# A change to a kernel

A Trainium2 kernel in raw Bass. Each change is traced through the code before it is run; then its result is given, and at the end why.

## The inputs

From the reference program:

~~~python
kernel_name = 'mk_decoder_postln_d1_seqx_r4_22f595'
~~~

The reference program's inputs, by name, type and shape:

~~~text
x: float32 [8, 256, 256]
ctx_768: float32 [8, 77, 192]
L0_attn_W_qkv: float32 [256, 768]
L0_attn_W_out: float32 [256, 256]
L0_xattn_Wq: float32 [256, 256]
L0_xattn_bq: float32 [256]
L0_xattn_Wk: float32 [192, 256]
L0_xattn_bk: float32 [256]
L0_xattn_Wv: float32 [192, 256]
L0_xattn_bv: float32 [256]
L0_ffn_expert_sel: float32 [32, 256]
L0_ffn_keys: float32 [32, 256, 128]
L0_ffn_values: float32 [32, 128, 256]
~~~

## The kernel

This version passes the check below. Parts that the changes do not touch are left out, as marked.

~~~python
from contextlib import ExitStack
import concourse.bass as bass
from concourse import mybir
F32 = mybir.dt.float32
BF16 = mybir.dt.bfloat16
I32 = mybir.dt.int32
U32 = mybir.dt.uint32
ALU = mybir.AluOpType
ACT = mybir.ActivationFunctionType
AX = mybir.AxisListType
P = 128
NEG = -1.0e30
MAGIC = 12582912.0
LN_EPS = 1e-5
def decoder_layer(nc, x, ctx_in, w_qkv, w_out, wq, bq, wk, bk, wv, bv, expert_sel, keys, values, out, rows_dram, parts_dram):
    B, S, D = x.shape
    LK, TXT = ctx_in.shape[1:]
    NE, _, ES = keys.shape
    TOPK, HEADS, DH, WIN = 4, 16, 16, 64
    DC = D // P
    TB = S // P
    NT = B * TB
    PAIRS = HEADS // 2
    HC = HEADS // DC
    GP = PAIRS // DC
    NQ = S // WIN
    NG = NQ * DC
# ... lines 28 to 30 left out
    ROW = D + 2
# ... lines 32 to 37 left out
    with ExitStack() as stack:
        def sb(name, shape, dt=F32):
            return stack.enter_context(nc.sbuf_tensor(name, shape, dt))
        def ps(name):
            return stack.enter_context(nc.psum_tensor(name, [P, 512], F32))
        def sem(name):
            return stack.enter_context(nc.semaphore(name))
# ... lines 45 to 53 left out
        row_id = sb("row_id", [P, TB, TOPK], I32)
        eps_col = sb("eps_col", [P, 1])
# ... lines 56 to 58 left out
        wq_sb = sb("wq_sb", [P, DC, D])
        wk_sb = sb("wk_sb", [P, D])
        wk2_sb = sb("wk2_sb", [TXT2, D])
        wv_sb = sb("wv_sb", [P, D])
        wv2_sb = sb("wv2_sb", [TXT2, D])
        bq_sb = sb("bq_sb", [P, DC])
        bk_sb = sb("bk_sb", [P, DC])
        bv_sb = sb("bv_sb", [LK, D])
        sel_rows = sb("sel_rows", [NE, D])
        sel_t = sb("sel_t", [P, DC, NE])
        keys_sb = sb("keys_sb", [P, NE, DC, ES])
# ... lines 70 to 79 left out
        qx = sb("qx", [P, DC * NQ, HC, WIN])
        kt = sb("kt", [P, DC, S])
        vw = sb("vw", [P, 3, PAIRS, VC])
# ... lines 83 to 88 left out
        r1 = sb("r1", [P, TB, D])
        x1 = sb("x1", [P, TB, D])
# ... lines 91 to 102 left out
        p2 = sb("p2", [P, TB, LK])
        p2t = sb("p2t", [LK, TB, P])
        r2 = sb("r2", [P, TB, D])
        xs = sb("xs", [P, TB, TOPK, ROW])
        x2t = sb("x2t", [P, DC, S])
# ... lines 108 to 110 left out
        top_v = sb("top_v", [P, TB, 8])
        top_i = sb("top_i", [P, TB, 8], U32)
        top_f = sb("top_f", [P, TB, TOPK])
        onehot = sb("onehot", [P, TB * TOPK, NE])
        picked = sb("picked", [P, TB, NE], BF16)
        so_far = sb("so_far", [P, NE], BF16)
        place = sb("place", [P, TB, NE])
        prod = sb("prod", [P, TB * TOPK, NE])
        slot_f = sb("slot_f", [P, TB * TOPK])
        slot = sb("slot", [P, TB * TOPK], U32)
        x2_all = sb("x2_all", [P, NT, D])
        bank_s = [ps(f"bank_s{i}") for i in range(SG)]
        bank_t = ps("bank_t")
        bank_o = ps("bank_o")
        bank_m = [ps(f"bank_m{i}") for i in range(3)]
        JOBS = ["xt", "q", "k", "v", "at", "op", "x2t", "x1t", "lg", "cq", "rk", "cs", "p2t", "co"]
        LATE = {**{j: 0 for j in ("xt", "q", "k", "v")},
                **{j: 1 for j in ("at", "op", "x1t", "cq", "cs", "p2t", "co")},
                **{j: 2 for j in ("x2t", "lg", "rk")}}
        job_bank = {j: bank_m[n % 3] for n, j in enumerate(JOBS)}
        done = {j: sem("pe_" + j) for j in JOBS}
        freed = {j: sem("free_" + j) for j in JOBS}
        wqkv_in = [sem(f"wqkv_in{i}") for i in range(3)]
        ctx_loaded = sem("ctx_loaded")
        weights_in = sem("weights_in")
# ... lines 136 to 143 left out
        slot_step = sem("slot_step")
        ln3_step = sem("ln3_step")
        stats_done = sem("stats_done")
# ... lines 147 to 170 left out
        x2_kept = sem("x2_kept")
# ... lines 172 to 174 left out
        slots_done = sem("slots_done")
        scattered = sem("scattered")
        pads_in = sem("pads_in")
        out_in = sem("out_in")
# ... lines 179 to 190 stand in the diff
        tile_at = sb("tile_at", [P, NE])
        ended = sb("ended", [P, NE])
        its_expert = sb("its_expert", [P, NE])
        tile_row = sb("tile_row", [P, NE])
# ... lines 195 to 197 left out
        row_tab = sb("row_tab", [1, NTILES], I32)
        exp_tab = sb("exp_tab", [1, NTILES], I32)
# ... lines 200 to 209 left out
        h_ready = sem("h_ready")
        y_done = sem("y_done")
        y_copied = sem("y_copied")
        y_sent = [sem(f"y_sent{i}") for i in range(RING)]
# ... lines 214 to 230 stand in the diff
            if not isinstance(n, int) or n > 0:
                eng.wait_ge(s, n)
            if not isinstance(n, int):
                eng.sem_inc(passed[eng_name(eng)], 1)
        def eng_name(eng):
            return str(eng.engine)
        def bank_free(eng, job, b):
# ... lines 238 to 240 left out
            w(eng, freed[last], min(count, B) if isinstance(b, int) else count)
        class Steps:
            def __init__(self, eng, s, per):
                self.eng, self.sem, self.per = eng, s, per
            def begin(self, b):
                self.base, self.n = b * self.per, 0
            def link(self, ins):
                self.n += 1
                ins.then_inc(self.sem, 1)
                self.eng.wait_ge(self.sem, self.base + self.n)
            def end(self):
                assert self.n == self.per, (self.n, self.per)
# ... lines 253 to 262 left out
        def _(sp):
            def x_of(b):
                return x[bass.ds(b, 1)].rearrange("a (t p) d -> p (a t) d", p=P)
            sp.dma_start(xf[:], x_of(0)).then_inc(xf_in, 16)
            for i in range(3):
                sp.dma_start(wqkv_sb[:, :, i * D:i * D + D], w_qkv[:, i * D:i * D + D].rearrange("(c p) n -> p c n", p=P))\
# ... lines 269 to 287 stand in the diff
                for j in range(HC):
                    sp.dma_start(qx[DH * j:DH * j + DH, :, j, :],
                                 qt[DH * j:DH * j + DH, :, :].rearrange("p c (n q) -> p (c n) q", q=WIN)).then_inc(qx_in[j // 2], 16)
# ... lines 291 to 293 left out
            def next_x(b):
                w(sp, done["xt"], b)
                sp.dma_start(xf[:], x_of(b)).then_inc(xf_in, 16)
            def next_residual(b):
                w(sp, freed["op"], b)
# ... lines 299 to 305 stand in the diff
                for c in range(DC):
                    sp.dma_start(keys_sb[:, e, c, :], keys[e, c * P:c * P + P, :].rearrange("e p f -> p e f"))\
                        .then_inc(experts_in, 16)
                sp.dma_start(values_sb[:, e, :], values[e].rearrange("e f v -> f e v")).then_inc(experts_in, 16)
                sp.dma_start(rows_dram.rearrange("(e r) d -> r e d", e=NE)[0:P, e],
                             pad_rows[:].unsqueeze(1).broadcast_to([P, EB, ROW])).then_inc(pads_in, 16)
# ... lines 312 to 321 left out
            with sp.Fori(2, B - 1) as b:
# ... lines 323 to 335 left out
            w(sp, scattered, 16 * TB * TOPK * B)
            def rows_of(i, k):
                w(sp, gx_done, i - RING + 1)
                w(sp, ids_kept, i - RING + 1)
                for j in range(2):
                    r = sp.value_load(row_tab[0:1, bass.ds(i * 2 + j, 1)], min_val=0, max_val=(NE - 1) * SEG + SEG - P)
                    sp.dma_start(xg[k][:, j, :], rows_dram[bass.ds(r, P), :]).then_inc(xg_in[k], 16)
            for k in range(RING):
                rows_of(k, k)
            with sp.Fori(1, NP2 // RING) as m:
# ... lines 346 to 350 left out
            def parts_of(t, k):
                w(sp, half_done, t - PR + 1)
                sp.dma_start(parts_sb[k], parts[bass.ds(t, 1)].rearrange("a p k d -> (a p) k d")).then_inc(parts_in[k], 16)
# ... lines 354 to 359 left out
            for q in range(NT // QT):
                w(sp, out_ready, QT * (q + 1))
                sp.dma_start(out_tiles[:, QT * q:QT * q + QT, :], x2_all[:, QT * q:QT * q + QT, :]).then_inc(out_in, 16)
            w(sp, out_in, 16 * (NT // QT))
        @block.gpsimd
        def _(pool):
            count = [0]
            def link(ins):
                count[0] += 1
                ins.then_inc(chain_p, 1)
                w(pool, chain_p, count[0])
# ... lines 371 to 379 left out
            for h in range(2):
                q = slice(WIN * h, WIN * h + WIN)
# ... lines 382 to 393 left out
            link(pool.memset(eps_col[:], LN_EPS))
            link(pool.iota(e_index[:], pattern=[[0, TB * TOPK], [1, NE]], base=0, channel_multiplier=0,
# ... lines 396 to 398 left out
            link(pool.iota(row_id[:], pattern=[[P * TOPK, TB], [1, TOPK]], base=0, channel_multiplier=TOPK))
# ... lines 400 to 404 left out
            pool.iota(pad_rows[:, D:D + 1].bitcast(I32), pattern=[[0, 1]], base=PAD_ID, channel_multiplier=0)\
                .then_inc(consts, 1)
            def scatter(b):
                w(pool, slots_done, b + 1)
                for t in range(TB):
# ... lines 410 to 418 stand in the diff
                    pool.indirect_dma_start(parts_dram, bass.IndirectOffsetOnAxis(ap=id_gate[k][:, j, 0:1].bitcast(U32), axis=0),
                                            yb[k][:, j, :], None, bounds_check=B * S * TOPK - 1,
                                            oob_is_err=False).then_inc(y_sent[k], 16)
            with pool.Fori(0, NP2 // RING) as m:
                for k in range(RING):
# ... lines 424 to 431 stand in the diff
            with pool.Fori(1, NT // PR) as m:
                for k in range(PR):
                    halves(m * PR + k, k, m)
        @block.tensor
# ... lines 436 to 442 stand in the diff
                        pe.transpose(bank_s[1 + h][:, i * LK:i * LK + LK], ctx_sb[:, n, 0:P], ident[0:LK, 0:LK])
                        pe.transpose([bank_t, bank_o][h][0:TXT2, i * LK:i * LK + LK], ctx_sb[:, n, P:TXT], ident[0:LK, 0:LK])
                for c in range(DC):
                    o = bank_s[1][:, HB * LK + c * NE:HB * LK + c * NE + NE]
                    last = pe.transpose(o, sel_rows[:, c * P:c * P + P], ident[0:NE, 0:NE])
                last.then_inc(ctx_turned, 1)
            def make_context(i):
# ... lines 450 to 453 left out
                if i < B // 2:
                    for n in range(2 * i, 2 * i + 2):
                        o = bank[0:LK, n % 2 * D:n % 2 * D + D]
                        pe.matmul(o, ctx_t[:, n * LK:n * LK + LK], wv_sb[:], start=True, stop=False)
                        last = pe.matmul(o, ctx2_t[:, n * LK:n * LK + LK], wv2_sb[:], start=False, stop=True)
                else:
                    c, h = (i - B // 2) // 2, i % 2
                    o = bank[:, 0:HB * LK]
                    f = slice(h * HB * LK, (h + 1) * HB * LK)
                    pe.matmul(o, wk_sb[:, c * P:c * P + P], ctx_t[:, f], start=True, stop=False)
                    last = pe.matmul(o, wk2_sb[:, c * P:c * P + P], ctx2_t[:, f], start=False, stop=True)
                last.then_inc(ctx_made, 1)
            def turn(job, b, src):
                bank_free(pe, job, b)
                for c in range(DC):
                    for t in range(TB):
                        o = job_bank[job][:, c * S + t * P:c * S + t * P + P]
                        last = pe.transpose(o, src(t, c), ident[:])
                last.then_inc(done[job], 1)
            def project(job, b, weights, src):
# ... lines 474 to 478 left out
                last.then_inc(done[job], 1)
            def project_rows(job, b, src, weights):
# ... lines 481 to 485 left out
                last.then_inc(done[job], 1)
            def score(b, g):
                qb, c = g // DC, g % DC
                k0, kw = keys_of(qb)
                n = b * NG + g
# ... lines 491 to 494 left out
                for a in range(GP):
                    if g == 0:
                        pe.wait_ge(qx_in[a], b * 32 + 32)
                    last = pe.matmul(o[:, a * kw:a * kw + kw], qx[:, c * NQ + qb, 2 * a:2 * a + 2, :].rearrange("p h q -> p (h q)"),
                                     kt[:, c, k0:k0 + kw], start=False, stop=True, skip_group_check=True)
                last.then_inc(s_ready, 1)
            def turn_probs(b, g):
                kw = keys_of(g // DC)[1]
                n = b * NG + g
# ... lines 504 to 508 left out
            def attend(b, g):
                qb, c = g // DC, g % DC
                kw = keys_of(qb)[1]
                n = b * NG + g
                window = [0, 0, 2, 1][qb]
                pe.wait_ge(pt_done, n + 1)
                w(pe, norm_done, 2 * n)
                if g == 0:
                    pe.wait_ge(freed["v"], b + 1)
                if g == 2 * DC:
                    pe.wait_ge(vw_in, b * 32 + 32)
                for a in range(GP):
                    last = pe.matmul(bank_o[:, a * VC:a * VC + VC], pt[g % 2][0:kw, a * P:a * P + P],
                                     vw[0:kw, window, c * GP + a, :], start=True, stop=True)
                last.then_inc(pv_done, 1)
            def round_(b, front, tail, late):
                t1, t2 = b - 1, b - 2
                first = isinstance(b, int) and b == 0
                if front:
                    pe.wait_ge(xf_in, b * 16 + 16)
# ... lines 529 to 541 stand in the diff
                    if first:
                        pe.wait_ge(wqkv_in[1], 16)
                    project("k", b, lambda k, c: wqkv_sb[:, k, D + c * P:D + c * P + P], xt)
                if tail:
                    attend(t1, NG - 1)
# ... lines 547 to 550 left out
                if tail:
                    bank_free(pe, "at", b)
                    pe.wait_ge(norm_done, t1 * (2 * NG) + 2 * NG)
                    for qb in range(NQ):
                        last = pe.transpose(job_bank["at"][:, qb * P:qb * P + P], att[:, qb, :], ident[:])
                    last.then_inc(done["at"], 1)
                if first:
                    turn_context()
                    pe.wait_ge(consts, 1)
                if front:
                    pe.wait_ge(freed["k"], b + 1)
# ... lines 562 to 568 stand in the diff
                    project_rows("op", b, att_t, lambda k: wo_sb[:, k, :])
                if front:
                    score(b, 1)
                if first:
# ... lines 573 to 579 stand in the diff
                if first:
                    make_context(2)
                for g in range(3, NG):
                    if front:
                        score(b, g)
                        turn_probs(b, g - 2)
                        attend(b, g - 3)
                    if first:
                        make_context(g)
                    if late and g == 4:
                        pe.wait_ge(freed["x2t"], t2 + 1)
                        bank_free(pe, "lg", b)
                        for t in range(TB):
                            for k in range(DC):
                                last = pe.matmul(job_bank["lg"][:, t * NE:t * NE + NE], x2t[:, k, t * P:t * P + P],
                                                 sel_t[:, k, :], start=(k == 0), stop=(k == DC - 1))
                        last.then_inc(done["lg"], 1)
                    if late and g == 5:
                        bank_free(pe, "rk", b)
                        pe.wait_ge(picked_done, t2 + 1)
# ... lines 600 to 604 left out
                        pe.matmul(o[:, NE:2 * NE], ones_bf[:], so_far[:], start=False, stop=True).then_inc(done["rk"], 1)
                    if not tail:
                        continue
                    if g == 3:
                        pe.wait_ge(x1_done, t1 * TB + TB)
                        turn("x1t", b, lambda t, c: x1[:, t, c * P:c * P + P])
                    if g == 4:
                        pe.wait_ge(freed["x1t"], t1 + 1)
                        project("cq", b, lambda k, c: wq_sb[:, k, c * P:c * P + P], x1t)
                    if g == 5:
                        bank_free(pe, "cs", b)
                        pe.wait_ge(freed["cq"], t1 + 1)
                        for t in range(TB):
                            for k in range(DC):
                                last = pe.matmul(job_bank["cs"][:, t * LK:t * LK + LK], q2t[:, k, t * P:t * P + P],
                                                 k2t[:, k, bass.ds(t1 * LK, LK)], start=(k == 0), stop=(k == DC - 1))
                        last.then_inc(done["cs"], 1)
                    if g == 6:
                        bank_free(pe, "p2t", b)
                        w(pe, freed["cs"], t1 + 1)
                        for t in range(TB):
                            last = pe.transpose(job_bank["p2t"][0:LK, t * P:t * P + P], p2[:, t, :], ident[:])
                        last.then_inc(done["p2t"], 1)
                    if g == 7:
                        bank_free(pe, "co", b)
                        pe.wait_ge(freed["p2t"], t1 + 1)
                        for t in range(TB):
                            last = pe.matmul(job_bank["co"][:, t * D:t * D + D], p2t[:, t, :],
                                             v2[:, bass.ds(t1, 1), :].rearrange("k a d -> k (a d)"), start=True, stop=True)
                        last.then_inc(done["co"], 1)
# ... lines 635 to 640 stand in the diff
                round_(b, True, True, True)
            round_(B, False, True, True)
            round_(B + 1, False, False, True)
            pe.wait_ge(freed["rk"], B)
            pe.wait_ge(slots_done, B)
# ... lines 646 to 652 left out
            def tiles(s, k):
                if not isinstance(s, int) or s < NP2:
# ... lines 655 to 662 left out
                if not isinstance(s, int) or 1 <= s <= NP2:
# ... lines 664 to 673 left out
                if not isinstance(s, int) or 2 <= s <= NP2 + 1:
# ... lines 675 to 677 left out
                    for j in range(2):
                        e = pe.value_load(exp_tab[0:1, bass.ds(i * 2 + j, 1)], min_val=0, max_val=NE - 1)
                        last = pe.matmul(bank_y[u][:, j * D:j * D + D], ht[u][:, j, :],
                                         values_sb[:, bass.ds(e, 1), :], start=True, stop=True)
# ... lines 682 to 690 left out
        def _(act):
# ... lines 692 to 703 left out
            def evict(job, t, dst, src=None):
                act.wait_ge(done[job], t + 1)
                act.activation(dst, job_bank[job][:, 0:DC * S] if src is None else src, ACT.Copy).then_inc(freed[job], 1)
            def rstd(which, t, mv, buf):
                act.wait_ge(var_done[which], t * TB + TB)
                act.activation(buf[:, 1, :], mv[:, :, 1], ACT.Ln, bias=eps_col[:]).then_inc(ln_done[which], 1)
                act.wait_ge(ln_done[which], t + 1)
                act.activation(buf[:, 2, :], buf[:, 1, :], ACT.Exp, scale=-0.5).then_inc(rstd_done[which], 1)
            def round_(b, front, tail, late):
                t1, t2 = b - 1, b - 2
# ... lines 714 to 721 left out
                if late:
                    rstd(1, t2, mv2, lnv2)
                if tail:
                    probs_copy(t1, NG - 1)
# ... lines 726 to 733 left out
                if late:
                    evict("x2t", t2, x2t[:].rearrange("p c s -> p (c s)"))
# ... lines 736 to 738 left out
                for g in range(3, NG):
# ... lines 740 to 742 left out
                    if late and g == 4:
                        act.wait_ge(done["lg"], t2 + 1)
                        act.activation(ex[:].rearrange("p t e -> p (t e)"), job_bank["lg"][:, 0:TB * NE], ACT.Exp, scale=-1.0)\
# ... lines 746 to 750 left out
                    if g == 4:
                        act.wait_ge(done["cq"], t1 + 1)
                        for c in range(DC):
                            ins = act.activation(q2t[:, c, :], job_bank["cq"][:, c * S:c * S + S], ACT.Identity,
                                                 bias=bq_sb[:, c:c + 1])
                        ins.then_inc(freed["cq"], 1)
                    if g == 5:
                        act.wait_ge(cneg_done, t1 + 1)
                        for t in range(TB):
                            ins = act.activation(p2[:, t, :], job_bank["cs"][:, t * LK:t * LK + LK], ACT.Exp,
                                                 bias=cneg[:, t:t + 1], scale=D ** -0.5, accum_out=csum[:, t:t + 1])
                        ins.then_inc(freed["cs"], 1)
                    if g == 6:
# ... lines 764 to 769 stand in the diff
                round_(b, True, True, True)
            round_(B, False, True, True)
            round_(B + 1, False, False, True)
            w(act, tables, 2)
            def keys_of_pair(i, par):
                w(act, h_done, i - 1)
                for j in range(2):
                    e = act.value_load(exp_tab[0:1, bass.ds(i * 2 + j, 1)], min_val=0, max_val=NE - 1)
                    ins = act.activation(expert_keys[par][:, j, :],
                                         keys_sb[:, bass.ds(e, 1), :, :].rearrange("p a c f -> p (a c f)"), ACT.Copy)
                ins.then_inc(keys_ready, 1)
            def tiles(i, par, more=True):
                if more:
                    keys_of_pair(i + 1, (par + 1) % 2)
                act.wait_ge(h_done, i + 1)
                w(act, y_done, i - 1)
                act.activation(ht[par][:].rearrange("p j t -> p (j t)"), [bank_t, bank_m[0]][par][:, 0:2 * P], ACT.Relu).then_inc(h_ready, 1)
            keys_of_pair(0, 0)
            tiles(0, 0)
            tiles(1, 1)
            with act.Fori(1, NP2 // 2 - 1) as m:
                tiles(m * 2, 0)
# ... lines 792 to 803 stand in the diff
            dve.memset(qx[:], 0.0).then_inc(qx_cleared, 1)
            def keep_context():
                dve.wait_ge(ctx_turned, 1)
                for h in range(2):
                    f = slice(h * HB * LK, (h + 1) * HB * LK)
# ... lines 809 to 815 stand in the diff
                if i < B // 2:
                    dve.tensor_tensor(out=v2[:, 2 * i:2 * i + 2, :], in0=bank[0:LK, :].rearrange("k (n d) -> k n d", n=2),
                                      in1=bv_sb[:].unsqueeze(1).broadcast_to([LK, 2, D]), op=ALU.add).then_inc(ctx_added, 1)
                else:
                    c, h = (i - B // 2) // 2, i % 2
                    dve.tensor_scalar(k2t[:, c, h * HB * LK:(h + 1) * HB * LK], bank[:, 0:HB * LK],
                                      bk_sb[:, c:c + 1], None, ALU.add).then_inc(ctx_added, 1)
            def soft_max(b, g):
                kw = keys_of(g // DC)[1]
                n = b * NG + g
# ... lines 826 to 830 left out
                dve.tensor_tensor(out=pb[g % SG][:, 0:GP * kw].rearrange("p (a j) -> p a j", a=GP), in0=s3,
                                  in1=mx[g % SG][:].unsqueeze(2).broadcast_to([P, GP, kw]), op=ALU.subtract)\
                    .then_inc(sub_done, 1)
            def normalise(b, g):
                qb, c = g // DC, g % DC
                n = b * NG + g
# ... lines 837 to 839 left out
                if g == 0:
                    w(dve, done["at"], b)
                dve.wait_ge(rs_done, n + 1)
                a3 = att[:, qb, c * GP * DH:(c + 1) * GP * DH].rearrange("p (a d) -> p a d", a=GP)
                for h in range(2):
                    q = slice(WIN * h, WIN * h + WIN)
                    dve.tensor_tensor(out=a3[q], in0=o3[q, :, h * DH:h * DH + DH],
                                      in1=rs[g % 2][q].unsqueeze(2).broadcast_to([WIN, GP, DH]), op=ALU.mult)\
                        .then_inc(norm_done, 1)
            ln1 = Steps(dve, ln1_step, TB + 4)
            ln2 = Steps(dve, ln2_step, 2 * TB + 4)
            tk = Steps(dve, topk_step, 10)
            sl = Steps(dve, slot_step, 4)
            def statistics(steps, which, r, st, mv, buf):
                for t in range(TB):
                    ins = dve.bn_stats(st[:, t, :], r[:, t, :])
# ... lines 856 to 861 left out
                for t in range(TB):
                    dve.bn_aggr(mv[:, t, :], st[:, t, :]).then_inc(var_done[which], 1)
            def sharpen(steps, which, t, mv, buf):
# ... lines 865 to 869 left out
                steps.link(dve.scalar_tensor_tensor(out=buf[:, 5, :], in0=buf[:, 4, :], scalar=1.5, in1=buf[:, 2, :],
                                                    op0=ALU.add, op1=ALU.mult))
            def out_residual(t1):
                ln1.begin(t1)
                dve.wait_ge(done["op"], t1 + 1)
                dve.wait_ge(xr_in, t1 * 16 + 16)
                dve.tensor_tensor(out=r1[:].rearrange("p t d -> p (t d)"), in0=job_bank["op"][:],
                                  in1=xr[:].rearrange("p t d -> p (t d)"), op=ALU.add).then_inc(freed["op"], 1)
                dve.wait_ge(freed["op"], t1 + 1)
                statistics(ln1, 0, r1, st1, mv1, lnv)
            def layer_norm1(t1):
                sharpen(ln1, 0, t1, mv1, lnv)
                w(dve, done["x1t"], t1)
                for t in range(TB):
                    ins = dve.tensor_scalar(x1[:, t, :], r1[:, t, :], mv1[:, t, 0:1], lnv[:, 5, t:t + 1],
                                            ALU.subtract, ALU.mult)
                    ins.then_inc(x1_done, 1)
                ln1.n += 2
            def cross_max(t1):
                dve.wait_ge(done["cs"], t1 + 1)
                dve.tensor_reduce(cmx[:], job_bank["cs"][:, 0:TB * LK].rearrange("p (t k) -> p t k", t=TB), AX.X,
                                  ALU.max).then_inc(cmx_done, 1)
                dve.wait_ge(cmx_done, t1 + 1)
                dve.tensor_scalar(cneg[:], cmx[:], -(D ** -0.5), None, ALU.mult).then_inc(cneg_done, 1)
            def cross_residual(t1):
                ln2.begin(t1)
                dve.wait_ge(freed["cs"], t1 + 1)
                ln2.link(dve.reciprocal(crec[:], csum[:]))
                dve.wait_ge(done["co"], t1 + 1)
                for t in range(TB):
                    ins = dve.scalar_tensor_tensor(out=r2[:, t, :], in0=job_bank["co"][:, t * D:t * D + D],
                                                   scalar=crec[:, t:t + 1], in1=x1[:, t, :], op0=ALU.mult, op1=ALU.add)
# ... lines 902 to 908 left out
                statistics(ln2, 1, r2, st2, mv2, lnv2)
            def layer_norm2(t2):
                ln2.begin(t2)
# ... lines 912 to 922 stand in the diff
                dve.wait_ge(freed["lg"], t2 + 1)
                tk.link(dve.tensor_scalar(ex1[:], ex[:], 1.0, None, ALU.add))
                tk.link(dve.reciprocal(gates[:], ex1[:]))
                w(dve, tk.sem, tk.base + tk.n)
                for t in range(TB):
                    ins = dve.max(top_v[:, t, :], gates[:, t, :])
                    if t == TB - 1:
                        tk.link(ins)
                    else:
                        ins.then_inc(tk.sem, 1)
                        tk.n += 1
                w(dve, tk.sem, tk.base + tk.n)
                for t in range(TB):
                    ins = dve.max_index(top_i[:, t, :], top_v[:, t, :], gates[:, t, :])
                    if t == TB - 1:
                        tk.link(ins)
                    else:
                        ins.then_inc(tk.sem, 1)
                        tk.n += 1
                tk.link(dve.tensor_copy(top_f[:], top_i[:, :, 0:TOPK]))
                tk.link(dve.tensor_tensor(out=onehot[:], in0=e_index[:],
                                          in1=top_f[:].rearrange("p t k -> p (t k)").unsqueeze(2).broadcast_to([P, TB * TOPK, NE]),
                                          op=ALU.is_equal))
# ... lines 946 to 954 stand in the diff
                sl.begin(t2)
                dve.wait_ge(done["rk"], t2 + 1)
                dve.tensor_tensor(out=place[:].rearrange("p t e -> p (t e)"), in0=job_bank["rk"][:, 0:TB * NE],
                                  in1=e_start[:].rearrange("p t e -> p (t e)"), op=ALU.add).then_inc(freed["rk"], 1)
                dve.wait_ge(freed["rk"], t2 + 1)
                with nc.allow_low_precision("small whole numbers"):
                    sl.link(dve.tensor_tensor(out=so_far[:], in0=so_far[:], in1=picked[:, 0, :], op=ALU.add))
                    sl.link(dve.tensor_tensor(out=so_far[:], in0=so_far[:], in1=picked[:, 1, :], op=ALU.add))
                sl.link(dve.tensor_tensor(out=prod[:].rearrange("p (t k) e -> p t k e", t=TB),
                                          in0=onehot[:].rearrange("p (t k) e -> p t k e", t=TB),
                                          in1=place[:].unsqueeze(2).broadcast_to([P, TB, TOPK, NE]), op=ALU.mult))
                sl.link(dve.tensor_reduce(slot_f[:], prod[:], AX.X, ALU.add))
                dve.tensor_copy(slot[:], slot_f[:]).then_inc(slots_done, 1)
                sl.end()
            def round_(b, front, tail, late):
                t1, t2 = b - 1, b - 2
                first = isinstance(b, int) and b == 0
                if tail:
                    normalise(t1, NG - 3)
                    normalise(t1, NG - 2)
                if front:
                    dve.wait_ge(done["k"], b + 1)
                    dve.tensor_copy(kt[:].rearrange("p c s -> p (c s)"), job_bank["k"][:]).then_inc(freed["k"], 1)
                if tail:
                    normalise(t1, NG - 1)
                if front:
                    if first:
                        dve.wait_ge(consts, 1)
                    dve.wait_ge(done["v"], b + 1)
                    w(dve, vw_in, b * 32)
                    dve.tensor_copy(vw[:, 0:TB, :, 0:2 * DH],
                                    job_bank["v"][:].rearrange("p (t a v) -> p t a v", t=TB, a=PAIRS)).then_inc(freed["v"], 1)
                if first:
                    keep_context()
                if late:
                    layer_norm2(t2)
# ... lines 991 to 1006 left out
                for g in range(3, NG):
# ... lines 1008 to 1032 left out
            tb.link(dve.tensor_scalar(tiles_of[:], tiles_of[:], MAGIC, None, ALU.add))
            tb.link(dve.tensor_scalar(tiles_of[:], tiles_of[:], MAGIC, None, ALU.subtract))
            tb.link(dve.tensor_tensor_scan(tiles_end[:], tiles_of[:], zeros[:], 0.0, ALU.add, ALU.add))
            tb.link(dve.tensor_scalar(ended[:], tiles_end[:], tile_no[:, 0:1], None, ALU.is_le))
            tb.link(dve.tensor_tensor(out=tiles_of[:], in0=tiles_end[:], in1=tiles_of[:], op=ALU.subtract))
            tb.link(dve.tensor_scalar(tiles_of[:], tiles_of[:], tile_no[:, 0:1], None, ALU.is_le))
            tb.link(dve.tensor_tensor(out=its_expert[:], in0=tiles_of[:], in1=ended[:], op=ALU.subtract))
            tb.link(dve.tensor_tensor(out=tile_at[:], in0=counts, in1=e_start[:, 0, :], op=ALU.add))
            tb.link(dve.scalar_tensor_tensor(out=tile_at[:], in0=tiles_end[:], scalar=-float(P), in1=tile_at[:],
                                             op0=ALU.mult, op1=ALU.add))
            tb.link(dve.scalar_tensor_tensor(out=tile_row[:], in0=tile_at[:], scalar=tile_no[:, 1:2], in1=its_expert[:],
                                             op0=ALU.add, op1=ALU.mult))
            tb.link(dve.tensor_tensor(out=tile_exp[:], in0=e_index[:, 0, :], in1=its_expert[:], op=ALU.mult))
            tb.link(dve.tensor_reduce(tile_col[:, 0:1], tile_row[:], AX.X, ALU.add))
            tb.link(dve.tensor_reduce(tile_col[:, 1:2], tile_exp[:], AX.X, ALU.add))
# ... lines 1048 to 1051 left out
            def tiles(s, k):
                u = k % 2
                if not isinstance(s, int) or s < NP2:
# ... lines 1055 to 1059 left out
                    dve.tensor_copy(id_gate[k][:].bitcast(I32), xg[k][:, :, D:D + 2].bitcast(I32)).then_inc(ids_kept, 1)
                if not isinstance(s, int) or s >= 2:
# ... lines 1062 to 1064 left out
                    for j in range(2):
                        ins = dve.tensor_scalar(yb[q][:, j, :], bank_m[1 + u][:, j * D:j * D + D], id_gate[q][:, j, 1:2], None,
                                                ALU.mult)
                    ins.then_inc(y_copied, 1)
            for s in range(RING):
                tiles(s, s)
            with dve.Fori(1, NP2 // RING) as m:
                for k in range(RING):
# ... lines 1073 to 1122 stand in the diff
    import numpy as np
    import concourse.bacc as bacc
    from concourse.bass_utils import run_bass_kernel_spmd as run
    nc = bacc.Bacc("TRN2", target_bir_lowering=False, num_devices=1)
# ... lines 1127 to 1139 left out
~~~

## The check

Each version is built for the chip and then run in the instruction-level simulator with its race detector on. The run must end, and the outputs must be finite and agree with the reference within bounds. A version can fail by a data race, a semaphore race, a deadlock, NaN or inf, wrong values, a read of memory that it has not written, or a refusal by the build. The simulator fills memory that was never written with NaN and refuses most reads of bytes that still belong to an earlier tile.

## Change 1, to the kernel above

~~~diff
--- before.py
+++ after.py
@@ -179,12 +179,15 @@
         def room(t, at, shape):
             flat = t[:].rearrange("p a b -> p (a b)")[:, at:at + shape[0] * shape[1]]
             return flat.rearrange("p (a b) -> p a b", a=shape[0])
+        spare = qx[:].rearrange("p n h q -> p (n h q)")
+        xs_last = spare[:, 0:TB * TOPK * ROW].rearrange("p (t k r) -> p t k r", t=TB, k=TOPK)
+        def xs_of(b):
+            return xs_last if isinstance(b, int) and b == B - 1 else xs[:]
         xg = [sb(f"xg{i}", [P, 2, ROW])[:] for i in range(2)] + [room(wqkv_sb, i * 2 * ROW, (2, ROW)) for i in range(2)]
         id_gate = [sb(f"id_gate{i}", [P, 2, 2]) for i in range(RING)]
         xgt = [t[:].rearrange("p a b -> p (a b)").rearrange("p (j c f) -> p j c f", j=2, c=DC) for t in (x1t, q2t)]
         expert_keys = [xt, qt]
         ht = [sb(f"ht{i}", [P, 2, P]) for i in range(2)]
-        spare = qx[:].rearrange("p n h q -> p (n h q)")
         yb = [spare[:, i * 2 * D:(i + 1) * 2 * D].rearrange("p (j d) -> p j d", j=2) for i in range(RING)]
         tiles_of = sb("tiles_of", [P, NE])
         tiles_end = sb("tiles_end", [P, NE])
@@ -214,17 +217,18 @@
         PR = 4
         QT = 4
         parts_sb = [spare[:, i * TOPK * D:(i + 1) * TOPK * D].rearrange("p (k d) -> p k d", k=TOPK) for i in range(PR)]
-        half = [kt, r1]
-        quarter = [x1[:, i, :] for i in range(2)]
+        expert_room = keys_sb[:].rearrange("p e c f -> p (e c f)")
+        half = [expert_room[:, i * 4 * D:(i + 1) * 4 * D].rearrange("p (t k d) -> p t k d", t=2, k=2) for i in range(2)]
+        quarter = [x1, r1]
         st3 = sb("st3", [P, NT, 6])
-        ln3 = sb("ln3", [P, 8, NT])
-        mean3 = sb("mean3", [P, NT])
+        mv3 = sb("mv3", [P, NT, 2])
+        ln3 = sb("ln3", [P, 7, NT])
         parts_in = [sem(f"parts_in{i}") for i in range(PR)]
         half_done = sem("half_done")
         sum_step = sem("sum_step")
         var3_done = sem("var3_done")
         rstd3_done = sem("rstd3_done")
-        mean3_done = sem("mean3_done")
+        shift_done = sem("shift_done")
         out_ready = sem("out_ready")
         passed = {}
         def w(eng, s, n):
@@ -269,19 +273,19 @@
                     .then_inc(wqkv_in[i], 16)
             sp.dma_start(ctx_sb[:], ctx_in.rearrange("b k t -> k b t")).then_inc(ctx_loaded, 16)
             sp.dma_start(sel_rows[:], expert_sel).then_inc(ctx_loaded, 16)
+            sp.dma_start(wk_sb[:], wk[0:P, :]).then_inc(ctx_loaded, 16)
+            sp.dma_start(wk2_sb[:], wk[P:TXT, :]).then_inc(ctx_loaded, 16)
+            sp.dma_start(wv_sb[:], wv[0:P, :]).then_inc(ctx_loaded, 16)
+            sp.dma_start(wv2_sb[:], wv[P:TXT, :]).then_inc(ctx_loaded, 16)
+            sp.dma_start(bv_sb[:], bv.partition_broadcast(LK)).then_inc(ctx_loaded, 16)
+            sp.dma_start(bk_sb[:], bk.rearrange("(c p) -> p c", p=P), allow_slow_non_contiguous=True).then_inc(ctx_loaded, 16)
             def load_weights():
-                sp.dma_start(wk_sb[:], wk[0:P, :]).then_inc(weights_in, 16)
-                sp.dma_start(wk2_sb[:], wk[P:TXT, :]).then_inc(weights_in, 16)
-                sp.dma_start(wv_sb[:], wv[0:P, :]).then_inc(weights_in, 16)
-                sp.dma_start(wv2_sb[:], wv[P:TXT, :]).then_inc(weights_in, 16)
-                sp.dma_start(bk_sb[:], bk.rearrange("(c p) -> p c", p=P), allow_slow_non_contiguous=True).then_inc(weights_in, 16)
-                sp.dma_start(bq_sb[:], bq.rearrange("(c p) -> p c", p=P), allow_slow_non_contiguous=True).then_inc(weights_in, 16)
-                sp.dma_start(bv_sb[:], bv.partition_broadcast(LK)).then_inc(weights_in, 16)
-                sp.dma_start(wq_sb[:], wq.rearrange("(c p) n -> p c n", p=P)).then_inc(weights_in, 16)
                 w_heads = w_out.rearrange("(a r d) n -> a d r n", r=2, d=DH)
                 for a in range(PAIRS):
                     sp.dma_start(wo_sb[DH * a:DH * a + DH], w_heads[a]).then_inc(weights_in, 16)
                 sp.dma_start(xr[:], x_of(0)).then_inc(xr_in, 16)
+                sp.dma_start(wq_sb[:], wq.rearrange("(c p) n -> p c n", p=P)).then_inc(weights_in, 16)
+                sp.dma_start(bq_sb[:], bq.rearrange("(c p) -> p c", p=P), allow_slow_non_contiguous=True).then_inc(weights_in, 16)
             def spread(b):
                 w(sp, freed["q"], b + 1)
                 w(sp, s_ready, NG * b)
@@ -299,7 +303,7 @@
                 sp.dma_start(xr[:], x_of(b)).then_inc(xr_in, 16)
             def keep_x2(b):
                 w(sp, x2_done, TB * (b + 1))
-                sp.dma_start(x2_all[:, bass.ds(b * TB, TB), :], xs[:, :, 0, 0:D]).then_inc(x2_kept, 16)
+                sp.dma_start(x2_all[:, bass.ds(b * TB, TB), :], xs_of(b)[:, :, 0, 0:D]).then_inc(x2_kept, 16)
             EB = NE // B
             def experts_of(b):
                 e = bass.ds(b * EB, EB)
@@ -410,9 +414,10 @@
                     for k in range(TOPK):
                         n = t * TOPK + k
                         pool.indirect_dma_start(rows_dram, bass.IndirectOffsetOnAxis(ap=slot[:, n:n + 1], axis=0),
-                                                xs[:, t, k, :], None).then_inc(scattered, 16)
-            with pool.Fori(0, B) as b:
+                                                xs_of(b)[:, t, k, :], None).then_inc(scattered, 16)
+            with pool.Fori(0, B - 1) as b:
                 scatter(b)
+            scatter(B - 1)
             def send(i, k):
                 w(pool, y_copied, i + 1)
                 for j in range(2):
@@ -424,8 +429,8 @@
                     send(m * RING + k, k)
             def halves(t, k, m):
                 w(pool, parts_in[k], m * 16 + 16)
-                w(pool, sum_step, (t - 1) * 2)
-                pool.tensor_tensor(out=half[k % 2][:], in0=parts_sb[k][:, 0:2, :], in1=parts_sb[k][:, 2:4, :],
+                w(pool, sum_step, t - k % 2 - 2)
+                pool.tensor_tensor(out=half[k // 2][:, k % 2, :, :], in0=parts_sb[k][:, 0:2, :], in1=parts_sb[k][:, 2:4, :],
                                    op=ALU.add).then_inc(half_done, 1)
             for k in range(PR):
                 halves(k, k, 0)
@@ -436,7 +441,7 @@
         def _(pe):
             HB = B // 2
             def turn_context():
-                pe.wait_ge(ctx_loaded, 32)
+                pe.wait_ge(ctx_loaded, 16 * 8)
                 for h in range(2):
                     for i in range(HB):
                         n = h * HB + i
@@ -529,13 +534,13 @@
                     turn("xt", b, lambda t, c: xf[:, t, c * P:c * P + P])
                 if tail:
                     turn_probs(t1, NG - 2)
-                    attend(t1, NG - 3)
                 if front:
                     pe.wait_ge(freed["xt"], b + 1)
                     if first:
                         pe.wait_ge(wqkv_in[0], 16)
                     project("q", b, lambda k, c: wqkv_sb[:, k, c * P:c * P + P], xt)
                 if tail:
+                    attend(t1, NG - 3)
                     turn_probs(t1, NG - 1)
                     attend(t1, NG - 2)
                 if front:
@@ -562,7 +567,6 @@
                     score(b, 0)
                 if first:
                     pe.wait_ge(ctx_kept, 5)
-                    pe.wait_ge(weights_in, 16 * (8 + PAIRS))
                     make_context(0)
                 if tail:
                     pe.wait_ge(freed["at"], t1 + 1)
@@ -573,7 +577,7 @@
                     make_context(1)
                 if late:
                     pe.wait_ge(x2_done, t2 * TB + TB)
-                    turn("x2t", b, lambda t, c: xs[:, t, 0, c * P:c * P + P])
+                    turn("x2t", b, lambda t, c: xs_of(t2)[:, t, 0, c * P:c * P + P])
                 if front:
                     score(b, 2)
                     turn_probs(b, 0)
@@ -635,6 +639,7 @@
             pe.wait_ge(ident_ready, 1)
             round_(0, True, False, False)
             pe.wait_ge(ctx_added, B)
+            pe.wait_ge(weights_in, 16 * (2 + PAIRS))
             round_(1, True, True, False)
             round_(2, True, True, True)
             with pe.Fori(3, B) as b:
@@ -764,6 +769,7 @@
                         evict("p2t", t1, p2t[:].rearrange("k t p -> k (t p)"), job_bank["p2t"][0:LK, 0:TB * P])
             act.preload_act_table_set("natural_log_exp_and_others")
             round_(0, True, False, False)
+            act.wait_ge(weights_in, 16 * (2 + PAIRS))
             round_(1, True, True, False)
             round_(2, True, True, True)
             with act.Fori(3, B) as b:
@@ -792,12 +798,22 @@
                 tiles(m * 2 + 1, 1)
             tiles(NP2 - 2, 0)
             tiles(NP2 - 1, 1, more=False)
+            def last_rstd(q):
+                f = slice(QT * q, QT * q + QT)
+                act.wait_ge(var3_done, QT * q + QT)
+                act.activation(ln3[:, 0, f], mv3[:, f, 1], ACT.Ln, bias=eps_col[:]).then_inc(rstd3_done, 1)
+                act.wait_ge(rstd3_done, 2 * q + 1)
+                act.activation(ln3[:, 1, f], ln3[:, 0, f], ACT.Exp, scale=-0.5).then_inc(rstd3_done, 1)
+            def last_rows(q):
+                act.wait_ge(shift_done, q + 1)
+                for t in range(QT * q, QT * q + QT):
+                    act.activation(x2_all[:, t, :], x2_all[:, t, :], ACT.Identity, scale=ln3[:, 5, t:t + 1],
+                                   bias=ln3[:, 6, t:t + 1]).then_inc(out_ready, 1)
             for q in range(NT // QT):
-                f = slice(QT * q, QT * q + QT)
-                act.wait_ge(var3_done, q + 1)
-                act.activation(ln3[:, 4, f], ln3[:, 3, f], ACT.Ln).then_inc(rstd3_done, 1)
-                act.wait_ge(rstd3_done, 2 * q + 1)
-                act.activation(ln3[:, 5, f], ln3[:, 4, f], ACT.Exp, scale=-0.5).then_inc(rstd3_done, 1)
+                last_rstd(q)
+                if q > 0:
+                    last_rows(q - 1)
+            last_rows(NT // QT - 1)
         @block.vector
         def _(dve):
             HB = B // 2
@@ -809,7 +825,7 @@
                     dve.tensor_copy(ctx_t[:, f], bank_s[1 + h][:, 0:HB * LK]).then_inc(ctx_kept, 1)
                     dve.tensor_copy(ctx2_t[:, f], [bank_t, bank_o][h][0:TXT2, 0:HB * LK]).then_inc(ctx_kept, 1)
                 dve.tensor_copy(sel_t[:].rearrange("p c e -> p (c e)"), bank_s[1][:, HB * LK:HB * LK + DC * NE]).then_inc(ctx_kept, 1)
-                dve.wait_ge(weights_in, 16 * (8 + PAIRS))
+                dve.wait_ge(ctx_loaded, 16 * 8)
             def add_bias(i):
                 dve.wait_ge(ctx_made, i + 1)
                 bank = ctx_piece(i)
@@ -912,11 +928,12 @@
                 ln2.n = 2 * TB
                 sharpen(ln2, 1, t2, mv2, lnv2)
                 ln2.end()
-                w(dve, scattered, t2 * (16 * TB * TOPK))
-                w(dve, x2_kept, t2 * 16)
-                w(dve, done["x2t"], t2)
+                if not isinstance(t2, int) or t2 < B - 1:
+                    w(dve, scattered, t2 * (16 * TB * TOPK))
+                    w(dve, x2_kept, t2 * 16)
+                    w(dve, done["x2t"], t2)
                 for t in range(TB):
-                    dve.tensor_scalar(xs[:, t, :, 0:D], r2[:, t, :].unsqueeze(1).broadcast_to([P, TOPK, D]),
+                    dve.tensor_scalar(xs_of(t2)[:, t, :, 0:D], r2[:, t, :].unsqueeze(1).broadcast_to([P, TOPK, D]),
                                       mv2[:, t, 0:1], lnv2[:, 5, t:t + 1], ALU.subtract, ALU.mult).then_inc(x2_done, 1)
             def top_experts(t2):
                 tk.begin(t2)
@@ -946,9 +963,9 @@
                 with nc.allow_low_precision("zeros and ones"):
                     dve.tensor_reduce(picked[:], onehot[:].rearrange("p (t k) e -> p t e k", t=TB), AX.X, ALU.add)\
                         .then_inc(picked_done, 1)
-                dve.tensor_copy(xs[:, :, :, D + 1:D + 2], top_v[:, :, 0:TOPK].unsqueeze(3)).then_inc(tk.sem, 1)
+                dve.tensor_copy(xs_of(t2)[:, :, :, D + 1:D + 2], top_v[:, :, 0:TOPK].unsqueeze(3)).then_inc(tk.sem, 1)
                 tk.n += 1
-                tk.link(dve.tensor_copy(xs[:, :, :, D:D + 1].bitcast(I32), row_id[:].unsqueeze(3)))
+                tk.link(dve.tensor_copy(xs_of(t2)[:, :, :, D:D + 1].bitcast(I32), row_id[:].unsqueeze(3)))
                 dve.tensor_scalar(row_id[:], row_id[:], S * TOPK, None, ALU.add).then_inc(row_id_done, 1)
                 tk.end()
             def rows(t2):
@@ -1073,50 +1090,44 @@
                     tiles(m * RING + k, k)
             for s in range(NP2, NP2 + 2):
                 tiles(s, s % RING)
+            l3 = Steps(dve, ln3_step, 4)
             def sums(t):
-                par = t % 2
-                dve.wait_ge(half_done, t + 1)
-                dve.tensor_tensor(out=quarter[par], in0=half[par][:, 0, :], in1=half[par][:, 1, :], op=ALU.add)\
+                par = t // 2 % 2
+                dve.wait_ge(half_done, t + 2)
+                dve.tensor_tensor(out=quarter[par][:], in0=half[par][:, :, 0, :], in1=half[par][:, :, 1, :], op=ALU.add)\
                     .then_inc(sum_step, 1)
-                dve.wait_ge(sum_step, t * 2 + 1)
-                dve.tensor_tensor(out=x2_all[:, t, :], in0=quarter[par], in1=x2_all[:, t, :], op=ALU.add).then_inc(sum_step, 1)
-                dve.wait_ge(sum_step, t * 2 + 2)
-                dve.bn_stats(st3[:, t, :], x2_all[:, t, :]).then_inc(stats_done, 1)
-            l3 = Steps(dve, ln3_step, 8)
+                dve.wait_ge(sum_step, t + 1)
+                dve.tensor_tensor(out=x2_all[:, t:t + 2, :], in0=quarter[par][:], in1=x2_all[:, t:t + 2, :], op=ALU.add)\
+                    .then_inc(sum_step, 1)
+                dve.wait_ge(sum_step, t + 2)
+                for i in range(t, t + 2):
+                    dve.bn_stats(st3[:, i, :], x2_all[:, i, :]).then_inc(stats_done, 1)
             def variance(q):
+                dve.wait_ge(stats_done, QT * q + QT)
+                for t in range(QT * q, QT * q + QT):
+                    dve.bn_aggr(mv3[:, t, :], st3[:, t, :]).then_inc(var3_done, 1)
+            def scale_and_shift(q):
                 f = slice(QT * q, QT * q + QT)
                 l3.begin(q)
-                dve.wait_ge(stats_done, QT * q + QT)
-                l3.link(dve.tensor_tensor(out=ln3[:, 0, f], in0=st3[:, f, 1], in1=st3[:, f, 4], op=ALU.add))
-                l3.link(dve.tensor_tensor(out=ln3[:, 1, f], in0=st3[:, f, 1], in1=st3[:, f, 4], op=ALU.subtract))
-                l3.link(dve.tensor_tensor(out=ln3[:, 2, f], in0=st3[:, f, 2], in1=st3[:, f, 5], op=ALU.add))
-                l3.link(dve.scalar_tensor_tensor(out=ln3[:, 1, f], in0=ln3[:, 1, f], scalar=0.25, in1=ln3[:, 1, f],
+                dve.wait_ge(var3_done, QT * q + QT)
+                dve.wait_ge(rstd3_done, 2 * q + 2)
+                l3.link(dve.tensor_scalar(ln3[:, 2, f], mv3[:, f, 1], LN_EPS, None, ALU.add))
+                l3.link(dve.tensor_tensor(out=ln3[:, 3, f], in0=ln3[:, 1, f], in1=ln3[:, 1, f], op=ALU.mult))
+                l3.link(dve.scalar_tensor_tensor(out=ln3[:, 4, f], in0=ln3[:, 3, f], scalar=-0.5, in1=ln3[:, 2, f],
                                                  op0=ALU.mult, op1=ALU.mult))
-                l3.link(dve.tensor_scalar(ln3[:, 2, f], ln3[:, 2, f], 1.0 / D, LN_EPS, ALU.mult, ALU.add))
-                dve.tensor_tensor(out=ln3[:, 3, f], in0=ln3[:, 1, f], in1=ln3[:, 2, f], op=ALU.add).then_inc(var3_done, 1)
-            def normalise_rows(q):
-                f = slice(QT * q, QT * q + QT)
-                dve.wait_ge(var3_done, q + 1)
-                dve.wait_ge(rstd3_done, 2 * q + 2)
-                l3.begin(q)
-                l3.n = 5
-                l3.link(dve.tensor_tensor(out=ln3[:, 6, f], in0=ln3[:, 5, f], in1=ln3[:, 5, f], op=ALU.mult))
-                l3.link(dve.scalar_tensor_tensor(out=ln3[:, 7, f], in0=ln3[:, 6, f], scalar=-0.5, in1=ln3[:, 3, f],
-                                                 op0=ALU.mult, op1=ALU.mult))
-                l3.link(dve.scalar_tensor_tensor(out=ln3[:, 6, f], in0=ln3[:, 7, f], scalar=1.5, in1=ln3[:, 5, f],
+                l3.link(dve.scalar_tensor_tensor(out=ln3[:, 5, f], in0=ln3[:, 4, f], scalar=1.5, in1=ln3[:, 1, f],
                                                  op0=ALU.add, op1=ALU.mult))
                 l3.end()
-                dve.tensor_scalar(mean3[:, f], ln3[:, 0, f], 0.5, None, ALU.mult).then_inc(mean3_done, 1)
-                dve.wait_ge(mean3_done, q + 1)
-                for t in range(QT * q, QT * q + QT):
-                    dve.tensor_scalar(x2_all[:, t, :], x2_all[:, t, :], mean3[:, t:t + 1], ln3[:, 6, t:t + 1],
-                                      ALU.subtract, ALU.mult).then_inc(out_ready, 1)
+                dve.scalar_tensor_tensor(out=ln3[:, 6, f], in0=mv3[:, f, 0], scalar=-1.0, in1=ln3[:, 5, f],
+                                         op0=ALU.mult, op1=ALU.mult).then_inc(shift_done, 1)
             dve.wait_ge(x2_kept, 16 * B)
             for q in range(NT // QT):
-                for t in range(QT * q, QT * q + QT):
+                for t in range(QT * q, QT * q + QT, 2):
                     sums(t)
                 variance(q)
-                normalise_rows(q)
+                if q > 0:
+                    scale_and_shift(q - 1)
+            scale_and_shift(NT // QT - 1)
 _INS = ["x", "ctx_768", "L0_attn_W_qkv", "L0_attn_W_out", "L0_xattn_Wq", "L0_xattn_bq", "L0_xattn_Wk", "L0_xattn_bk",
         "L0_xattn_Wv", "L0_xattn_bv", "L0_ffn_expert_sel", "L0_ffn_keys", "L0_ffn_values"]
 def kernel(**inputs):
~~~

### Trace

1. Hunks in order.
- Names: `spare` moves up. `xs_last` is a view of qx, and `xs_of(b)` picks it for the integer b == B-1.
- Final sum: `half` moves into keys_sb, and `quarter` becomes [x1, r1]. `mv3` replaces `mean3`, `ln3` has 7 rows, and `shift_done` replaces `mean3_done`.
- SP: six weight loads move from `weights_in` to `ctx_loaded`, leaving 2 + PAIRS on `weights_in`. `keep_x2` reads `xs_of(b)`.
- Pool: the scatter loop is Fori(0, B-1) plus `scatter(B - 1)`. `halves` gets a new wait and target.
- PE: `ctx_loaded` 128, `attend(t1, NG-3)` after project q, x2t from `xs_of(t2)`, and the weights wait before round 1.
- ACT: weights wait, `last_rstd`, `last_rows`.
- DVE: `keep_context` waits on `ctx_loaded`; `layer_norm2` drops three waits for t2 == B-1; xs writes go through `xs_of`; the final sums work in pairs.

2. Sizes. HEADS*DH gives D = 256, so DC = 2. The window list has four entries, so NQ = 4, S = 256, TB = 2, and NG = 8. `make_context` covers 0..7 and `ctx_added` reaches B, so B = 8. `xs_last` needs 2*4*258 = 2064 elements, while qx has 8*8*64 = 4096 per partition. It fits.

3. Loads. `ctx_loaded` receives 2 + 6 = 8 DMAs, and both waits ask 128. wk, wk2, wv, wv2 are read by `make_context` after `turn_context`. bk and bv are read by `add_bias` after the DVE wait. `weights_in` gets 8 + 2 = 10 DMAs, or 160. PE waits 160 before round 1, where wo and wq are first read, and ACT waits 160 before bq. The old code needed these loads inside round 0, so waiting later adds no cycle.

4. PE reorder. Can project q block because attend(t1, 5) has not run? It needs `freed["xt"]` and its job bank. The pt buffer for group 6 is pt[0], whose last reader is attend 4, in the previous round. The bank of q is bank_m1, last used by "co" in the previous round. The ACT order here is left out, but nothing printed makes either one need attend 5. No cycle appears.

5. `xs_last` over qx: are the earlier uses of qx finished? DVE writes it in round B+1. In round B-1 DVE consumes every score of batch B-1, so PE reads of qx are over, and PE itself waited for `qx_in` from the spread DMAs. That is ordered.

6. Waits removed in `layer_norm2` for t2 = 7: `w(dve, scattered, t2 * (16 * TB * TOPK))`, `x2_kept` and `done["x2t"]`. For xs itself they are not needed, because the destination is different. What else did the first one protect? `scatter(b)` uses `IndirectOffsetOnAxis(ap=slot[:, n:n + 1], axis=0)`: each scatter also reads `slot`, and `slot` is a single [P, 8] buffer.

7. Follow `slot`. In round B = 8, `rows(6)` ends with `dve.tensor_copy(slot[:], slot_f[:]).then_inc(slots_done, 1)`, bringing `slots_done` to 7. Pool `scatter(6)` passes `w(pool, slots_done, 7)` and issues eight indirect DMAs reading slot[:, 0..7], each adding 16 to `scattered`. In round 9, `rows(7)` writes slot again. Before the change, DVE had waited in `layer_norm2(7)` for scattered >= 7*128 = 896, meaning all of scatter(6) had landed. Now that wait is gone.

8. Does another wait replace it? `rows(7)` waits `done["rk"]` >= 8, `freed["rk"]` and its own `sl` steps. `top_experts(7)` waits `freed["lg"]` and its own steps. PE produces rk and lg from x2t, picked and so_far, waiting on `x2_done` and `picked_done`, never on Pool or `scattered`. SP's wait on `scattered` comes after the batches. So if Pool or its DMAs lag, DVE overwrites `slot` while scatter(6) still has to read its offsets. For t2 = 1..6 the retained wait protects it (t2 = 3 waits 384). The middle trips are safe; the last is not. Lines 991 to 1032 of the vector block are partly unseen, but no printed line orders the pair.

9. `keep_x2(7)` against yb. It reads spare 0..255 and 1032..1287, and yb[0] covers 0..511. DVE writes yb after the y matmuls, behind xg loads that SP issues after `scattered` reaches 1024. So the scatter reads are finished. `x2_kept` of 128, however, is waited only by `dve.wait_ge(x2_kept, 16 * B)`, after all tiles. The Trainium skill (DMA: Bandwidth & Descriptors) says that within one engine's queue a later completion implies earlier reads finished, though writes are not, and gives the completion semaphore as the ordering an author has. On silicon the read is probably over; as a recorded order it is a second doubtful pair.

10. Final sums. Pool at t = 4, k = 0 waits 4-0-2 = 2; t = 5 waits 5-1-2 = 2; t = 6 and 7 wait 4. Pair t adds two to `sum_step`, so half[0] is reused only after pair 0. DVE waits `half_done` 2, 4, ..., 16. Each half takes 1024 elements of keys_sb, which has NE*DC*ES with NE a multiple of 8. Its last reads precede the last y, which precedes the parts, subject to the left-out SP lines.

11. Final norm. `var3_done` gets four per q and is waited at 4q+4. `rstd3_done` is waited at 2q+1 and 2q+2. There are four links in `l3`, per = 4. Row 5 is (1.5 - 0.5*v*r*r)*r, and row 6 is -mean*row 5. ACT computes x*scale + bias after `shift_done` q+1, by which time DVE's bn_stats reads are complete. `out_ready` receives 16 increments. Values are right, and the DVE and ACT orders do not cross.

12. Weighing. The surest fault is the unordered pair on `slot`: the offset reads of scatter(B-2) against the `tensor_copy` of rows(B-1), exposed by dropping the `scattered` wait. The yb overlap with keep_x2(B-1) comes next and is of the same kind. No deadlock or wrong formula was found. The forecast is a data race reported by the detector; some chance remains that a left-out wait covers it.

Verdict before the run: it fails with a data race (chance of passing: 14 in 100).

### Result

The version failed with a data race.

~~~text
RaceCondition: Single-core race (core 0)
WRITE(slot) without proper synchronization with prior op READ(slot) that updates scattered to 784, but this WRITE only waited on scattered >= 768.
Prior Instruction I-688 :  PL DMACopy out=[dt.float32@rows_set:[[258, 69632], [1, 258]]] in=[dt.float32@xs_set:[[2064, 128], [1, 258]], dt.uint32@slot_set:[[8, 128], [1, 1]], R[Pool_last_index_686]] queue=qPoolDynamic mode=Copy oob_is_err=True cce_op=AluOpType.bypass single_packet=False ant_dge_precooked=False  update:S[scattered]+=16
Current Instruction I-3859 : DVE TensorCopy wait:S[slot_step]>=32 out=[dt.uint32@slot_set:[[8, 128], [1, 8]]] in=[dt.float32@slot_f_set:[[8, 128], [1, 8]]]  update:S[slots_done]++1
~~~

## Trying a fix

Steps 6 to 8 found it: 768 is DVE's `scattered` wait at t2 = 6, 784 the first DMA of `scatter(6)`, and the write is `rows(7)`'s copy into `slot`, which needs 896. Step 9's slip, `keep_x2(7)` against `yb`, needs `x2_kept` 128 before the tiles.

~~~diff
--- before.py
+++ after.py
@@ -982,4 +982,6 @@
                                           in1=place[:].unsqueeze(2).broadcast_to([P, TB, TOPK, NE]), op=ALU.mult))
                 sl.link(dve.tensor_reduce(slot_f[:], prod[:], AX.X, ALU.add))
+                if isinstance(t2, int) and t2 == B - 1:
+                    w(dve, scattered, t2 * (16 * TB * TOPK))
                 dve.tensor_copy(slot[:], slot_f[:]).then_inc(slots_done, 1)
                 sl.end()
@@ -1084,4 +1086,5 @@
                                                 ALU.mult)
                     ins.then_inc(y_copied, 1)
+            dve.wait_ge(x2_kept, 16 * B)
             for s in range(RING):
                 tiles(s, s)
@@ -1121,5 +1124,4 @@
                 dve.scalar_tensor_tensor(out=ln3[:, 6, f], in0=mv3[:, f, 0], scalar=-1.0, in1=ln3[:, 5, f],
                                          op0=ALU.mult, op1=ALU.mult).then_inc(shift_done, 1)
-            dve.wait_ge(x2_kept, 16 * B)
             for q in range(NT // QT):
                 for t in range(QT * q, QT * q + QT, 2):
~~~

The wait for 896 covers all offset reads of `scatter(6)`; `scatter(7)` needs the following `slots_done`, so its increments come after that wait. The moved wait orders `keep_x2(7)` before `yb` is written. Neither adds a cycle if SP issues that copy before the row loads, which is likely but rests on left-out lines. Another overlap hidden by the first message is the remaining risk. Chance of passing: 84 in 100.

The patched version passed the check.

The run confirms the order on `slot`: the wait for 896 cures the race, though the patched version was not run on a chip. It gives up the overlap of `scatter(6)` with the last `slot` copy and keeps `xs_last`. The moved `x2_kept` wait was not tested alone, so "needs `x2_kept` 128 before the tiles" is unproven; the first `yb` write is under `s >= 2`. Its safety from deadlock rested on left-out lines.

## Why change 1 failed

The rule comes from the message: an engine's write must be ordered after an earlier DMA's read of the same bytes. Before the change, one wait in `layer_norm2` protected both operands of the scatters, its data `xs` and its offsets; only the data got a second home.

A chip could be harmed (not run). The architecture page calls unsynchronised access by independent engines a real hazard, and a late Pool would scatter batch 6's rows to batch 7's places.

The trace in hindsight. The forecast before the run was right. Steps 6, 7 and 8 decided it, and they hold.

Step 9's second suspect, `keep_x2(7)` against `yb`, was never reported. The patched version orders it explicitly, so its pass does not show whether that wait was needed. Within one ring a later packet's write comes after an earlier packet's read. SP issues the row loads, so they cover the earlier copy's reads if it was issued first and both use the same rings, which left-out lines would have to show.

Steps 4, 5, 8 and 10 rest partly on left-out lines. Step 10's room in `keys_sb` also rests on `ES`, which is 128 by the input list. The pass shows no build or simulator fault there.

To carry over. When a wait is dropped because one buffer got a second copy, list every other buffer that the instructions counted by that semaphore read or write, and find what still orders each one. Here the scatter's offset operand `slot` relied on the wait as much as its data operand `xs`.
